# A change to a kernel

A Trainium2 kernel in Tile for eight cores. Each change is traced through the code before it is run; then its result is given, and at the end why.

## The inputs

From the reference program:

~~~python
kernel_name = 'mk_xattn_seq_d1_seqx_r4_088bf2'
~~~

The reference program's inputs, by name, type and shape, before any split over the cores:

~~~text
x: bfloat16 [8, 112, 320]
ctx_2048: bfloat16 [8, 375, 512]
fside_S_0: bfloat16 [112]
L0_xattn_W_q: bfloat16 [320, 320]
L0_xattn_W_k: bfloat16 [512, 320]
L0_xattn_W_v: bfloat16 [512, 320]
L0_xattn_W_k_ip: bfloat16 [512, 320]
L0_xattn_W_v_ip: bfloat16 [512, 320]
L0_xattn_W_out: bfloat16 [320, 320]
L0_xattn_b_out: bfloat16 [320]
~~~

## The kernel

This version passes the check below.

~~~python
import numpy as np
import ml_dtypes
from concourse import mybir
from concourse.libnrt import PhysicalAddress, get_dma_mask_from_physical, logical_to_physical_core_id
BF = mybir.dt.bfloat16
F32 = mybir.dt.float32
ACT = mybir.ActivationFunctionType
ALU = mybir.AluOpType
AX = mybir.AxisListType
ET = mybir.EngineType
S, C, T, E = 112, 320, 375, 512
H, DH, NT = 20, 16, 4
TX = T - NT
TP = 384
TCH = [(0, 128), (128, 128), (256, 115)]
TROW = [128, 128, 119]
COFF = [0, 128, 192]
CORES = ("core_a", "core_b", "hbm")
BANK = 2048
W4 = 4 * S
QP = W4 + 16
OP = 8 * S + 16
OCH = [(0, 0), (64, 64), (192, 0)]
G1H = 8
LO, HI = 1e-15, 1e15
IPLIM = 40.0
GC = 3 * H + H * NT
GOOD = int(np.float32(GC * S + 100).view(np.int32))
def input_shard_spec():
    return {"x": (CORES, None, None), "ctx_2048": (CORES, None, None)}
def _consts():
    m = np.zeros((128, 10), np.float32)
    p = np.arange(128)
    m[:, 0] = 0.25 * ((p // 16) % 2 == 0)
    m[:, 1] = 0.25 * ((p // 16) % 2 == 1)
    m[p, 2 + p // 16] = 1.0
    return m
def kernel(tc, ins, outs):
    nc = tc.nc
    x, ctx, fs = ins["x"], ins["ctx_2048"], ins["fside_S_0"]
    wq, wk, wv = ins["L0_xattn_W_q"], ins["L0_xattn_W_k"], ins["L0_xattn_W_v"]
    wki, wvi, wo, bo = (ins["L0_xattn_W_k_ip"], ins["L0_xattn_W_v_ip"],
                        ins["L0_xattn_W_out"], ins["L0_xattn_b_out"])
    out = outs[0]
    cst_d = nc.inline_tensor(_consts().astype(ml_dtypes.bfloat16), name="cst")
    V, A, P, M = nc.vector, nc.scalar, nc.gpsimd, nc.tensor
    with tc.sbuf_pool(name="sb", bufs=1) as sb, tc.psum_pool(name="ps", bufs=1) as ps:
        def st(shape, dt, name):
            return sb.tile(shape, dt, name=name)
        cnt = [0]
        def pt(bank, shape, dt=F32):
            cnt[0] += 1
            return ps.tile(shape, dt, name=f"ps{cnt[0]}", tag=f"ps{cnt[0]}", offset=bank * BANK)
        cst = st([128, 10], BF, "cst_s")
        hm = st([128, 2], F32, "hm")
        ident = st([128, 128], BF, "ident")
        cx = st([128, 3, E], BF, "cx")
        xs = st([S, C], BF, "xs")
        wqs = st([128, 3, TP], BF, "wqs")
        wos = st([128, 3, C], BF, "wos")
        wks = st([128, 4, TP], BF, "wks")
        wvs = st([128, 4, C], BF, "wvs")
        wkis = st([128, 4, C], BF, "wkis")
        wvis = st([128, 4, C], BF, "wvis")
        fss = st([S, 1], BF, "fss")
        bos = st([1, C], BF, "bos")
        warm = st([128, 512], BF, "warm")
        tiny = st([128, 1], F32, "tiny")
        textT = st([128, 4, TP], BF, "textT")
        xT = st([128, 3, S], BF, "xT")
        qB = st([128, 2, 3, S], BF, "qB")
        kT = st([128, 3, TP], BF, "kT")
        G = st([128, 3, T], BF, "G")
        VA = st([128, 3, H, DH + 1 + NT], BF, "VA")
        ones = st([128, 128], BF, "ones")
        eall = st([128, 3, 3, OP], BF, "eall")
        pall = st([128, 5, 3, QP], BF, "pall")
        kB = st([128, 3, 32], BF, "kB")
        vB = st([128, 3, 80], BF, "vB")
        ipn = st([128, NT], F32, "ipn")
        ipr = st([128, NT], F32, "ipr")
        ipp = st([128, 2, 3, NT], F32, "ipp")
        gw = [st([128, T - i * 128], BF, f"gw{i}") for i in range(2)]
        gm = st([S, GC], BF, "gm")
        cl = st([S, H, 4], F32, "cl")
        bad = st([1, 1], F32, "bad")
        cnts = st([1, GC], F32, "cnts")
        en = [st([S, T], BF, f"en{i}") for i in range(2)]
        mx = st([S, H], F32, "mx")
        ipsq = st([128, 4, NT], BF, "ipsq")
        cm = st([128, H], F32, "cm")
        ipa = st([S, H, NT], F32, "ipa")
        vw = [st([128, C], BF, f"vw{g}") for g in range(2)]
        txt = st([S, H, DH], BF, "txt")
        pip = [st([S, 128], BF, f"pip{g}") for g in range(2)]
        fsf = st([S, 1], F32, "fsf")
        txtT = st([128, 3, S], BF, "txtT")
        pipT = [st([128, S], BF, f"pipT{g}") for g in range(2)]
        mine = st([S, C], BF, "mine")
        r4 = lambda w: w[:, :].rearrange("(c p) f -> p c f", p=128)
        for i, q in ((0, nc.sync), (1, nc.scalar), (2, nc.sync)):
            n = TROW[i]
            q.dma_start(out=cx[0:n, i, :], in_=ctx[0, i * 128:i * 128 + n, :])
        nc.scalar.dma_start(out=wks[:, :, 0:C], in_=r4(wk))
        nc.sync.dma_start(out=xs[:], in_=x[0])
        nc.sync.dma_start(out=cst[:], in_=cst_d[:, :])
        nc.sync.dma_start(out=wqs[:, 0:2, 0:C], in_=wq[0:256, :].rearrange("(c p) f -> p c f", p=128))
        nc.sync.dma_start(out=wqs[64:128, 2, 0:C], in_=wq[256:320, :])
        nc.sync.dma_start(out=wvs[:], in_=r4(wv))
        nc.sync.dma_start(out=wkis[:], in_=r4(wki))
        nc.sync.dma_start(out=wvis[:], in_=r4(wvi))
        nc.sync.dma_start(out=wos[:, 0, :], in_=wo[0:128, :])
        nc.sync.dma_start(out=wos[64:128, 1, :], in_=wo[128:192, :])
        nc.sync.dma_start(out=wos[:, 2, :], in_=wo[192:320, :])
        nc.sync.dma_start(out=fss[:], in_=fs[:].unsqueeze(1))
        nc.sync.dma_start(out=bos[:], in_=bo[:].unsqueeze(0))
        V.memset(warm[:], 0.0)
        V.memset(tiny[:], 1.0)
        P.memset(ident[:], 1.0)
        P.affine_select(ident[:], ident[:], pattern=[[-1, 128]], compare_op=ALU.is_equal, fill=0.0,
                        base=0, channel_multiplier=1)
        P.memset(textT[:, :, T:TP], 0.0)
        for i in range(2):
            P.memset(gw[i][:, 0:128], 1.0)
            P.memset(gw[i][:, 128:TX - i * 128], 2.0)
            P.memset(gw[i][:, TX - i * 128:], 1.0)
        P.memset(wqs[0:64, 2, :], 0.0)
        P.memset(ones[:], 1.0)
        P.memset(cm[:], -0.5)
        P.tensor_copy(hm[:], cst[:, 0:2])
        P.tensor_copy(wqs[:, :, C:], wqs[:, :, 256:C])
        P.tensor_copy(wks[:, :, C:], wks[:, :, 256:C])
        P.memset(VA[:, :, :, DH:DH + 1], 1.0)
        P.memset(eall[:, 0:2, :, 8 * S:], 0.0)
        P.memset(eall[:, 2, :, W4:W4 + 16], 0.0)
        P.memset(vB[:], 0.0)
        P.memset(pall[:, :, :, W4:], 0.0)
        P.memset(wos[0:64, 1, :], 0.0)
        P.memset(pip[0][:], 0.0)
        P.memset(pip[1][:], 0.0)
        P.memset(vw[0][:], 0.0)
        P.memset(vw[1][:], 0.0)
        with tc.manual_schedule(engines={ET.PE, ET.Activation, ET.DVE}):
            A.preload_act_table_set("natural_log_exp_and_others")
            A.activation(tiny[:], tiny[:], ACT.Exp)
            wp = pt(7, [128, 512])
            for _ in range(5):
                M.matmul(wp[:], lhsT=warm[:, 0:128], rhs=warm[:], start=True, stop=True)
            for i in range(3):
                n = TROW[i]
                p = pt(i, [128, 4, 128], BF)
                for c in range(4):
                    M.transpose(p[:, c, 0:n], cx[0:n, i, c * 128:(c + 1) * 128], ident[0:n, 0:n])
                (A.copy if i == 1 else V.tensor_copy)(textT[:, :, i * 128:i * 128 + n], p[:, :, 0:n])
            M.matmul(wp[:], lhsT=warm[:, 0:128], rhs=warm[:], start=True, stop=True)
            def cols(w, c, j):
                return w[:, c, 128 * j:128 * j + 128]
            def kt(j, b):
                p = pt(b, [128, TP])
                for c in range(4):
                    M.matmul(p[:], lhsT=cols(wks, c, j), rhs=textT[:, c, :], start=c == 0, stop=c == 3)
                (V.tensor_copy if j else A.copy)(kT[:, j, :], p[:])
            def gram(i, b):
                o, n = TCH[i]
                p = pt(b, [128, T - o])
                for c in range(4):
                    M.matmul(p[0:n, :], lhsT=textT[:, c, o:o + n], rhs=textT[:, c, o:T], start=c == 0, stop=c == 3)
                if i < 2:
                    V.tensor_tensor(G[0:n, i, o:], p[0:n, :], gw[i][0:n, :], ALU.mult)
                else:
                    V.tensor_copy(G[0:n, i, o:], p[0:n, :])
            def ipnorm():
                n2p = pt(2, [128, NT])
                for c in range(4):
                    M.matmul(n2p[:], lhsT=ones[:], rhs=ipsq[:, c, :], start=c == 0, stop=c == 3)
                V.tensor_scalar(ipn[:], n2p[:], 1e-24, 4.0, ALU.max, ALU.mult)
                P.tensor_tensor(ipr[:], ipn[:], cm[:, 0:NT], ALU.pow)
            def rnd(o, i):
                tt = [0, 0, 1, 1] if (o, i) == (2, 0) else [i] * 4
                p = pt(0, [128, 4, 512])
                rr = range(2, 4) if (o, i) == (2, 2) else range(4)
                for r in rr:
                    M.matmul(p[:, r, 0:2 * S].rearrange("p (e s) -> p e s", e=2),
                             lhsT=kT[32 * r:32 * r + 32, o, tt[r] * 128:tt[r] * 128 + 128],
                             rhs=qB[32 * r:32 * r + 32, :, o, :], start=True, stop=True)
                n = TCH[i][1]
                if o < 2:
                    d = eall[0:n, o, i, 0:8 * S].rearrange("p (r f) -> p r f", r=4)
                elif i == 0:
                    d = eall[0:n, o, 0:2, 0:W4].rearrange("p i (r f) -> p i r f", r=2)
                else:
                    d = eall[0:n, o, i, 0:W4].rearrange("p (r f) -> p r f", r=2)
                v = p[0:n, rr[0]:, 0:2 * S]
                A.activation(d, v.rearrange("p (i r) f -> p i r f", i=2) if (o, i) == (2, 0) else v, ACT.Exp)
            def vproj(i, b):
                o, n = TCH[i]
                p = pt(b, [128, C])
                for c in range(4):
                    M.matmul(p[0:n, :], lhsT=textT[:, c, o:o + n], rhs=wvs[:, c, :], start=c == 0, stop=c == 3)
                V.tensor_copy(VA[0:n, i, :, 0:DH], p[0:n, :].rearrange("p (h d) -> p h d", h=H))
                P.tensor_tensor(VA[0:n, i, :, DH + 1:], G[0:n, i, TX:].unsqueeze(1).broadcast_to([n, H, NT]),
                                ipr[0:n, :].unsqueeze(1).broadcast_to([n, H, NT]), ALU.mult)
            def eT(q, i, n):
                b = (q % 2) * W4
                return eall[0:n, q // 2, i, b:b + W4]
            def y(q, jj):
                oj, nj = TCH[jj]
                p = pt(4 + jj, [128, W4])
                for i in range(jj + 1):
                    n = TCH[i][1]
                    M.matmul(p[0:nj, :], lhsT=G[0:n, i, oj:oj + nj], rhs=eT(q, i, n), start=i == 0, stop=i == jj)
                V.tensor_tensor(pall[0:nj, q, jj, 0:W4], eT(q, jj, nj), p[0:nj, :], ALU.mult)
            def av(q, a, a0):
                for h in range(4):
                    b = (q % 2) * W4 + h * S
                    for i in range(3):
                        n = TCH[i][1]
                        M.matmul(a[:, a0 + h, 0:21], lhsT=eall[0:n, q // 2, i, b:b + 128], rhs=VA[0:n, i, 4 * q + h, :], start=i == 0, stop=i == 2)
            def nn(q, a, a0, ii=(0, 1, 2)):
                for h in range(4):
                    for i in ii:
                        n = TCH[i][1]
                        M.matmul(a[:, a0 + h, 21:22], lhsT=pall[0:n, q, i, h * S:h * S + 128], rhs=ones[0:n, 0:1], start=i == 0, stop=i == 2)
            def ipproj():
                p = pt(7, [128, 2, 3, NT])
                for g, w in ((0, wkis), (1, wvis)):
                    for j in range(3):
                        o = OCH[j][0] if g else COFF[j]
                        for c in range(4):
                            M.matmul(p[:, g, j, :], lhsT=w[:, c, o:o + 128], rhs=textT[:, c, TX:T], start=c == 0, stop=c == 3)
                V.tensor_copy(ipp[:], p[:])
                for j in range(3):
                    for g in range(2):
                        lo = OCH[j][1] if g else 0
                        nh = (128 - lo) // 16
                        c0 = 4 * (OCH[j][0] + lo) // 16
                        d = vB[lo:128, j, c0:c0 + nh * NT] if g else kB[:, j, :]
                        h0 = 2 + lo // 16
                        P.tensor_tensor(
                            d.rearrange("p (h m) -> p h m", m=NT),
                            ipp[lo:128, g, j, :].unsqueeze(1).broadcast_to([128 - lo, nh, NT]),
                            cst[lo:128, h0:h0 + nh].unsqueeze(2).broadcast_to([128 - lo, nh, NT]), ALU.mult)
            def ipscore():
                p = pt(7, [S, H * NT])
                for j in range(3):
                    k0 = 16 if j == 2 else 0
                    for e in range(2):
                        M.matmul(p[:, 32 * j:32 * j + 32 - k0], lhsT=qB[:, e, j, :], rhs=kB[:, j, k0:], start=e == 0, stop=e == 1)
                V.tensor_copy(ipa[:].rearrange("p h m -> p (h m)"), p[:])
                V.tensor_scalar(cl[:], ipa[:], -IPLIM, IPLIM, ALU.max, ALU.min)
                V.tensor_tensor(gm[:, 3 * H:].rearrange("p (h m) -> p h m", m=NT), cl[:], ipa[:], ALU.is_equal)
            def vwmm(g, b):
                h0, nh = (0, G1H) if g == 0 else (G1H, H - G1H)
                p = pt(b, [128, C])
                for j in range(3):
                    M.matmul(p[0:nh * NT, :], lhsT=vB[:, j, h0 * NT:(h0 + nh) * NT], rhs=wos[:, j, :], start=j == 0, stop=j == 2)
                A.copy(vw[g][0:nh * NT, :], p[0:nh * NT, :])
            class Grp:
                def __init__(self, g, h0, nh, a, tag=""):
                    self.g, self.h0, self.nh, self.a = g, h0, nh, a
                    t = lambda name, shape: st(shape, F32, f"{name}{g}{tag}")
                    self.D, self.D2, self.L, self.y, self.dn = (t(k, [S, nh]) for k in ("D", "D2", "L", "y", "dn"))
                    self.cl = t("cl", [S, nh, 2])
                    self.sm = t("sm", [S, nh, NT])
                def bc(self, v):
                    return v.unsqueeze(2).broadcast_to([S, self.nh, NT])
                def dd(self):
                    V.tensor_copy(self.D[:], self.a[0:S, :, DH])
                def rd(self):
                    V.reciprocal(self.dn[:], self.D[:])
                    V.scalar_tensor_tensor(self.D2[:], self.D[:], 1e-24, self.D[:], ALU.mult, ALU.mult)
                def text(self):
                    V.tensor_tensor(txt[:, self.h0:self.h0 + self.nh, :], self.a[0:S, :, 0:DH],
                                    self.dn[:].unsqueeze(2).broadcast_to([S, self.nh, DH]), ALU.mult)
                def rsq(self, h0, nh):
                    A.activation(self.L[:, h0:h0 + nh], self.a[0:S, h0:h0 + nh, 21], ACT.Ln)
                    A.activation(self.y[:, h0:h0 + nh], self.L[:, h0:h0 + nh], ACT.Exp, scale=-0.5)
                def good(self):
                    v = self.a[0:S, :, DH:22:21 - DH]
                    g = gm[:, 3 * self.h0:3 * (self.h0 + self.nh)].rearrange("p (h k) -> p h k", k=3)
                    V.tensor_scalar(self.cl[:], v, LO, HI, ALU.max, ALU.min)
                    V.tensor_tensor(g[:, :, 0:2], self.cl[:], v, ALU.is_equal)
                    V.tensor_tensor(g[:, :, 2], self.cl[:, :, 1], self.D2[:], ALU.is_ge)
                def sem(self):
                    V.tensor_tensor(self.sm[:], self.a[0:S, :, 17:21], self.bc(self.y[:]), ALU.mult)
                def add(self):
                    V.tensor_tensor(self.sm[:], self.sm[:], ipa[:, self.h0:self.h0 + self.nh, :], ALU.add)
                    A.activation(self.sm[:], self.sm[:], ACT.Exp)
                def tot(self):
                    V.tensor_reduce(self.dn[:], self.sm[:], AX.X, ALU.add)
                def inv(self):
                    V.reciprocal(self.dn[:], self.dn[:])
                def prob(self):
                    V.scalar_tensor_tensor(pip[self.g][:, 0:self.nh * NT].rearrange("p (h m) -> p h m", m=NT),
                                           self.sm[:], fsf[:, 0:1], self.bc(self.dn[:]), ALU.mult, ALU.mult)
                def safe_y(self):
                    V.tensor_copy(self.D[:], self.a[0:S, :, DH])
                    V.reciprocal(self.dn[:], self.D[:])
                    V.tensor_tensor(self.L[:], self.a[0:S, :, 21], self.dn[:], ALU.mult)
                    V.tensor_tensor(self.L[:], self.L[:], self.dn[:], ALU.mult)
                    V.tensor_scalar(self.L[:], self.L[:], 1e-24, None, ALU.max)
                    P.tensor_tensor(self.y[:], self.L[:], cm[0:S, 0:self.nh], ALU.pow)
                    V.tensor_tensor(self.y[:], self.y[:], self.dn[:], ALU.mult)
                def safe_add(self):
                    V.tensor_tensor(self.sm[:], self.sm[:], ipa[:, self.h0:self.h0 + self.nh, :], ALU.add)
                    V.tensor_reduce(self.D2[:], self.sm[:], AX.X, ALU.max)
                    V.tensor_tensor(self.sm[:], self.sm[:], self.bc(self.D2[:]), ALU.subtract)
                    A.activation(self.sm[:], self.sm[:], ACT.Exp)
            tf = txt[:].rearrange("p h d -> p (h d)")
            def res(po):
                for k in range(2):
                    f = slice(160 * k, 160 * k + 160)
                    M.matmul(po[k][:], lhsT=ident[0:S, 0:S], rhs=xs[:, f], start=True, stop=False)
                    M.matmul(po[k][:], lhsT=ones[0:1, 0:S], rhs=bos[:, f], start=False, stop=False)
            def acc(po, l, r, stop=False):
                for k in range(2):
                    M.matmul(po[k][:], lhsT=l, rhs=r[:, 160 * k:160 * k + 160], start=False, stop=stop)
            def outT(b, src, dst, eng):
                p = pt(b, [128, len(src), S], BF)
                for j, t in enumerate(src):
                    M.transpose(p[:, j, :], t, ident[0:S, 0:S])
                for j, t in enumerate(dst):
                    eng(t, p[:, j, :])
            V.tensor_tensor(ipsq[:], textT[:, :, TX:T], textT[:, :, TX:T], ALU.mult)
            kt(0, 4)
            p = pt(3, [128, 3, S], BF)
            for j in range(3):
                M.transpose(p[:, j, :], xs[:, COFF[j]:COFF[j] + 128], ident[0:S, 0:S])
            V.tensor_copy(xT[:], p[:])
            gram(2, 5)
            ipnorm()
            q0 = pt(7, [128, S])
            q1 = pt(6, [128, 2, S])
            for j in range(3):
                for k in range(3):
                    M.matmul(q1[:, j - 1, :] if j else q0[:], lhsT=cols(wqs, k, j), rhs=xT[:, k, :],
                             start=k == 0, stop=k == 2)
            for e in range(2):
                V.tensor_scalar(qB[:, e, 0, :], q0[:], hm[:, e:e + 1], None, ALU.mult)
            for e in range(2):
                A.activation(qB[:, e, 1:3, :], q1[:], ACT.Copy, scale=hm[:, e:e + 1])
            gram(0, 4)
            rnd(0, 0)
            gram(1, 7)
            kt(1, 5)
            rnd(0, 1)
            vproj(0, 4)
            kt(2, 6)
            rnd(0, 2)
            vproj(1, 7)
            vproj(2, 5)
            rnd(1, 0)
            y(0, 0), y(0, 2)
            rnd(1, 1)
            ipproj()
            y(0, 1)
            rnd(1, 2)
            y(1, 0), y(1, 2)
            ipscore()
            rnd(2, 0)
            y(1, 1)
            a1 = pt(7, [128, G1H, 22])
            av(0, a1, 0)
            nn(0, a1, 0)
            rnd(2, 2)
            y(2, 0), y(2, 1)
            av(1, a1, 4)
            nn(1, a1, 4)
            g1 = Grp(0, 0, G1H, a1)
            g1.rsq(0, G1H)
            a2 = pt(0, [128, H - G1H, 22])
            g2 = Grp(1, G1H, H - G1H, a2)
            y(2, 2)
            g1.dd()
            g1.rd()
            av(2, a2, 0)
            y(3, 0), y(3, 1)
            nn(2, a2, 0)
            g1.text()
            g1.sem()
            g1.add()
            y(3, 2)
            av(3, a2, 4)
            av(4, a2, 8)
            y(4, 0)
            nn(3, a2, 4)
            g1.tot()
            g1.inv()
            y(4, 1)
            g2.rsq(0, 8)
            g2.dd()
            y(4, 2)
            vwmm(0, 1)
            vwmm(1, 2)
            nn(4, a2, 8)
            V.tensor_copy(fsf[:], fss[:])
            g1.prob()
            g2.rsq(8, 4)
            g2.rd()
            g2.sem()
            g2.text()
            g2.add()
            g2.good()
            g1.good()
            txtp = lambda: outT(4, [tf[:, 0:128], pip[0][:]], [txtT[:, 0, :], pipT[0][:]], A.copy)
            txtq = lambda: outT(5, [tf[:, 64:192], tf[:, 192:320]], [txtT[:, 1, :], txtT[:, 2, :]], A.copy)
            txtp()
            txtq()
            fp = pt(6, [1, GC])
            M.matmul(fp[:], lhsT=ones[0:S, 0:1], rhs=gm[:], start=True, stop=True)
            A.activation(cnts[:], fp[:], ACT.Copy, accum_out=bad[:])
            g2.tot()
            g2.inv()
            g2.prob()
            good = nc.values_load(bad[:].bitcast(mybir.dt.int32), engines=(ET.PE, ET.Activation, ET.DVE, ET.Pool))
            with tc.If(good < GOOD):
                k = 0
                for o in range(3):
                    for r in range(2 if o == 2 else 0, 4):
                        for e in range(2):
                            h = 16 + 2 * (r - 2) + e if o == 2 else 8 * o + 2 * r + e
                            x0 = (2 * (r - 2) + e if o == 2 else 2 * r + e) * S
                            k += 1
                            p = pt(1 + k % 2, [S, T])
                            M.matmul(p[:], lhsT=qB[32 * r:32 * r + 32, e, o, :], rhs=kT[32 * r:32 * r + 32, o, 0:T],
                                     start=True, stop=True)
                            V.tensor_reduce(mx[:, h:h + 1], p[:, 0:TX], AX.X, ALU.max)
                            V.tensor_scalar(mx[:, h:h + 1], mx[:, h:h + 1], -1.0, None, ALU.mult)
                            A.activation(en[k % 2][:], p[:], ACT.Exp, bias=mx[:, h:h + 1])
                            pT = pt(3, [128, 3, S], BF)
                            for i in range(3):
                                c, n = TCH[i]
                                M.transpose(pT[0:n, i, :], en[k % 2][:, c:c + n], ident[0:S, 0:S])
                                V.tensor_copy(eall[0:n, o, i, x0:x0 + S], pT[0:n, i, :])
                b1, b2 = pt(7, [128, G1H, 22]), pt(0, [128, H - G1H, 22])
                s1, s2 = Grp(0, 0, G1H, b1, "s"), Grp(1, G1H, H - G1H, b2, "s")
                for q in range(5):
                    for jj in range(3):
                        y(q, jj)
                    av(q, b2 if q > 1 else b1, 4 * q - (G1H if q > 1 else 0))
                    nn(q, b2 if q > 1 else b1, 4 * q - (G1H if q > 1 else 0))
                for g in (s1, s2):
                    g.safe_y()
                    g.text()
                    g.sem()
                    g.safe_add()
                    g.tot()
                    g.inv()
                    g.prob()
                txtp()
                txtq()
            po = [pt(k, [S, 160]) for k in (1, 3)]
            res(po)
            for j in range(3):
                acc(po, txtT[:, j, :], wos[:, j, :])
            acc(po, pipT[0][:], vw[0][:])
            outT(7, [pip[1][:]], [pipT[1][:]], V.tensor_copy)
            acc(po, pipT[1][:], vw[1][:], stop=True)
            A.copy(mine[:, 0:160], po[0][:])
            V.tensor_copy(mine[:, 160:320], po[1][:])
        every = st([S, 7, C], BF, "every")
        P.memset(every[:], 0.0)
        nc.scalar.dma_start(out=out[0], in_=mine[:])
        with tc.collective(replica_groups=[list(range(8))], shared_outs=[every[:]], sems=1) as cc:
            (recv,) = cc.sems
            for arm in tc.SwitchCoreId([ET.Pool]):
                me, node = arm.logical % 8, arm.node_id_4
                phys = [logical_to_physical_core_id(arm.logical - me + r, node) for r in range(8)]
                mask = [get_dma_mask_from_physical(f, phys[0]) for f in phys]
                if me:
                    root = PhysicalAddress.from_phys(phys[0], node_id=node)
                    cc.remote_dma(every[:, me - 1, :], mine[:], remote_sem=recv, pid=root.pnc, routing_id=root.rid,
                                  dma_engine_mask=mask[me])
                else:
                    cc.wait_entry_barrier(synchronizes=[every[:]])
                    cc.wait_inc(recv, sum(m.bit_count() for m in mask[1:]), acquire=[every[:]])
        nc.sync.dma_start(out=out[1:8].rearrange("b s c -> s b c"), in_=every[:])
~~~

## The check

Each version is built for the chip and then run in the instruction-level simulator with its race detector on. The run must end, and the outputs must be finite and agree with the reference within bounds. A version can fail by a data race, a semaphore race, a deadlock, NaN or inf, wrong values, a read of memory that it has not written, or a refusal by the build. The simulator fills memory that was never written with NaN and refuses most reads of bytes that still belong to an earlier tile. Tile gives a tile its slot at its first write; tiles of one tag take their slots in the order in which the code first writes them, while other ready work may be reordered; a deadlock over slots is found when the kernel is built.

## Change 1, to the kernel above

~~~diff
--- before.py
+++ after.py
@@ -97,6 +97,7 @@
         txtT = st([128, 3, S], BF, "txtT")
         pipT = [st([128, S], BF, f"pipT{g}") for g in range(2)]
         mine = st([S, C], BF, "mine")
+        safe = st([S, C], BF, "safe")
         r4 = lambda w: w[:, :].rearrange("(c p) f -> p c f", p=128)
         for i, q in ((0, nc.sync), (1, nc.scalar), (2, nc.sync)):
             n = TROW[i]
@@ -412,6 +413,18 @@
             g2.tot()
             g2.inv()
             g2.prob()
+            def proj():
+                po = [pt(k, [S, 160]) for k in (1, 3)]
+                res(po)
+                for j in range(3):
+                    acc(po, txtT[:, j, :], wos[:, j, :])
+                acc(po, pipT[0][:], vw[0][:])
+                outT(7, [pip[1][:]], [pipT[1][:]], V.tensor_copy)
+                acc(po, pipT[1][:], vw[1][:], stop=True)
+                return po
+            po = proj()
+            A.copy(mine[:, 0:160], po[0][:])
+            V.tensor_copy(mine[:, 160:320], po[1][:])
             good = nc.values_load(bad[:].bitcast(mybir.dt.int32), engines=(ET.PE, ET.Activation, ET.DVE, ET.Pool))
             with tc.If(good < GOOD):
                 k = 0
@@ -449,18 +462,13 @@
                     g.prob()
                 txtp()
                 txtq()
-            po = [pt(k, [S, 160]) for k in (1, 3)]
-            res(po)
-            for j in range(3):
-                acc(po, txtT[:, j, :], wos[:, j, :])
-            acc(po, pipT[0][:], vw[0][:])
-            outT(7, [pip[1][:]], [pipT[1][:]], V.tensor_copy)
-            acc(po, pipT[1][:], vw[1][:], stop=True)
-            A.copy(mine[:, 0:160], po[0][:])
-            V.tensor_copy(mine[:, 160:320], po[1][:])
+                po = proj()
+                for k in range(2):
+                    V.tensor_copy(safe[:, 160 * k:160 * k + 160], po[k][:])
+                P.tensor_copy(mine[:], safe[:])
         every = st([S, 7, C], BF, "every")
         P.memset(every[:], 0.0)
-        nc.scalar.dma_start(out=out[0], in_=mine[:])
+        nc.sync.dma_start(out=out[0], in_=mine[:])
         with tc.collective(replica_groups=[list(range(8))], shared_outs=[every[:]], sems=1) as cc:
             (recv,) = cc.sems
             for arm in tc.SwitchCoreId([ET.Pool]):
~~~

### Trace

1. The hunks in order.
 - Hunk 1 adds the SBUF tile `safe`, shape [S, C] bf16 = [112, 320], under its own name in pool `sb`.
 - Hunk 2 defines `proj()`, calls it before `values_load`, and writes `mine` from banks 1 and 3 by ScalarE and VectorE. `proj()` also uses bank 7 through `outT`.
 - Hunk 3 removes the projection after the If. It calls `proj()` again inside the If, copies `po` to `safe` on VectorE, then `safe` to `mine` on Pool.
 - Hunk 3 also moves the `out[0]` DMA from the scalar queue to the sync queue.

2. Space for `safe`. A row is 320 × 2 = 640 bytes. The largest tiles are `eall` (9 × 912 × 2 = 16416 bytes) and `pall` (15 × 464 × 2 = 13920 bytes). `every` is 4480 bytes, and the weights and text tiles run to about 3 KB each or less. The whole stays far under the roughly 208 KiB that the Trainium skill gives as usable per partition. Closed.

3. Names in `proj()`. It uses `pt`, `res`, `acc`, `outT`, `txtT`, `pipT`, `pip`, `vw` and `wos`, all defined above. `po` inside is local and is returned. `cnt` grows at each `pt` call, so the second call makes new tags, not second tiles of the first tags. The outer `k` is an integer counter in the If. The loop `for k in range(2)` rebinds it only after its last use.

4. First call, inputs. `txtT[:, 0, :]` and `pipT[0]` come from `txtp()`, and `txtT[:, 1:3, :]` from `txtq()`, both before the call. `pip[1]` is written by `g2.prob()` over 12 × 4 = 48 columns, and the other 80 hold zero from `P.memset(pip[1][:], 0.0)`. `vw[0]` and `vw[1]` are zeroed and then partly filled by `vwmm`. `xs` and `bos` are loaded at the top. Every operand therefore has a writer under that name before its first read.

5. Are banks 1, 3 and 7 free at the first call?
 - Bank 1 was last held by `vwmm(0, 1)`, whose only reader is `A.copy(vw[0]...)`, issued earlier.
 - Bank 3 was last part of the four-bank tile of `rnd(2, 2)`, read by its Exp, issued earlier.
 - Bank 7 held `a1`. Its last readers are `g1.text`, `g1.sem` and `g1.good`, all above `txtp()`.
 - `a2` is in bank 0, and `fp` is in bank 6.
 No earlier tile has an accessor after the new one's first write, so the in-order engine streams contain no slot cycle. Tile orders the reuse by its dependencies.

6. Accumulation in the first call. For k = 0, `res` runs the identity matmul with `start=True` in bank 1, then the bias without start. For k = 1 the same runs in bank 3. Next come three `acc` pairs, one for `pipT[0]`, then the transpose in bank 7, and a last pair with `stop=True`. The Trainium skill says a first matmul clears written bits only in its own 2 KiB bank and the quadrants it writes. Output rows are 160 × 4 = 640 bytes, so each fits one bank. The bank 7 transpose cannot clear the bits of banks 1 or 3.

7. Evacuation. `A.copy(mine[:, 0:160], po[0][:])` reads bank 1 and `V.tensor_copy(mine[:, 160:320], po[1][:])` reads bank 3. The banks differ, so these two copies cannot collide. The destination halves are disjoint and cover all 320 columns. This gives a full `mine` on the path that skips the If.

8. `values_load` now follows the projection in program order. `bad` is written by `A.activation(cnts[:], fp[:], ... accum_out=bad[:])` and nothing in `proj()` touches it. The branch value is unchanged.

9. The If body's banks after the first call.
 - Heads alternate `pt(1 + k % 2)`: the first has k = 1, bank 2, the second k = 2, bank 1, and the twentieth k = 20, bank 1. Bank 1's earlier holder is `po[0]`, already copied by ScalarE. Bank 2's is `vwmm(1, 2)`, already copied.
 - `pT` takes bank 3 after `po[1]` was copied.
 - `b1` takes bank 7 after the transpose tile was read by `V.tensor_copy` into `pipT[1]`. `b2` takes bank 0 after `a2`.
 - `y` uses banks 4, 5 and 6, whose earlier holders were all read before the If.

10. Can the If overwrite inputs that the first projection still reads? `txt`, `pip`, `txtT` and `pipT` are rewritten in the body. Their earlier readers are PE transposes and matmuls and ScalarE copies issued before the branch. Tile tracks write-after-read, and the tile names are the same. No unordered write arises from the printed lines.

11. Second call. `txtp()` and `txtq()` refresh `txtT` and `pipT[0]`; `s2.prob()` has refreshed `pip[1]`. The call claims bank 1 after the last head's tile, bank 3 after the last `pT`, and bank 7 after `b1`, last read by `s1.text` and `s1.sem`. `start=True` in `res` overwrites anything left. The results are the corrected projection.

12. The body's new copies. `V.tensor_copy(safe[:, 160 * k:...], po[k][:])` for k = 0 and 1 fills columns 0:160 and 160:320. `P.tensor_copy(mine[:], safe[:])` has SBUF on both sides. This matters because the Trainium skill bars GpSimd from PSUM, and the detour through `safe` respects that. Pool is in the `engines` tuple of `values_load` and already runs `safe_y`'s pow in the same body. `safe` is first written and only read inside the body, like the `Grp(..., "s")` tiles. The Pool write of `mine` follows the ScalarE and VectorE writes through a tracked write-after-write.

13. Consumers of `mine`. On the skipped path the writers are ScalarE and VectorE; on the taken path the last writer is Pool. Could the sync DMA, whose engine did not take the branch, read early or wait for an increment that a skipped body never makes? Tile treats the If as one unit and generates all semaphores. The kernel already has a sync DMA after the If that depends on Pool work, the one reading `every[:]` after `P.memset(every[:], 0.0)`, so Pool's count must hold its meaning on both paths. How the builder balances the skipped body is not printed. `cc.remote_dma` runs on Pool and also needs the ScalarE and VectorE writes, which Tile tracks as reads of `mine`.

14. The DMA queue. A plain bf16 SBUF-to-DRAM copy is legal from SP, and the Trainium skill puts SP and ACT both on hardware descriptor generation. `out[0]` and `out[1:8]` are disjoint, so no order between the two is needed.

15. On inputs that need the safe path, the Pool copy replaces all 112 × 320 elements of `mine`. On ordinary inputs the values match the old path. `safe` holds bf16, so the last copy rounds nothing further.

16. Weighing. No certain fault was found. The riskiest access is the read of `mine` by the sync DMA and the remote DMA after a conditional Pool write. It is closed by Tile's tracking of `mine` through `P.tensor_copy(mine[:], safe[:])` and the full write before the branch. The remaining doubt is the builder's handling of that conditional writer for an engine outside the If. The forecast is a pass.

Verdict before the run: it passes the check (chance of passing: 82 in 100).

### Result

The version passed the check.

## Why change 1 passed

A near version deadlocked:

~~~text
concourse.bass_interp.DeadlockException: Deadlock detected!
Tile ps54_682 (needed by I-683, InstMatmult from kernel.py::445) is waiting for a slot of tag 'ps54' (without tag= or offset=, a tile's tag is its name) of pool 'ps' (bufs=1); live tiles on the bytes of that tag's free slots: ps51_650.
If tiles on the same bytes must be live at the same time, give one of them other bytes, for example with offset= or a larger ring window.
Core 0, ins I-684, InstTensorCopy from kernel.py::446 deadlocked waiting for instruction I-683, InstMatmult from kernel.py::445 to complete in instruction I-684
[cut]
~~~

From that version to this one:

~~~diff
--- before.py
+++ after.py
@@ -414,6 +414,6 @@
             g2.inv()
             g2.prob()
-            po = [pt(k, [S, 160]) for k in (1, 3)]
             def proj():
+                po = [pt(k, [S, 160]) for k in (1, 3)]
                 res(po)
                 for j in range(3):
@@ -422,5 +422,6 @@
                 outT(7, [pip[1][:]], [pipT[1][:]], V.tensor_copy)
                 acc(po, pipT[1][:], vw[1][:], stop=True)
-            proj()
+                return po
+            po = proj()
             A.copy(mine[:, 0:160], po[0][:])
             V.tensor_copy(mine[:, 160:320], po[1][:])
@@ -462,5 +463,5 @@
                 txtp()
                 txtq()
-                proj()
+                po = proj()
                 for k in range(2):
                     V.tensor_copy(safe[:, 160 * k:160 * k + 160], po[k][:])
~~~

The place most easily broken is the lifetime of banks 1 and 3. In this version `po = [pt(k, [S, 160]) for k in (1, 3)]` stands inside `proj()`, so each call makes two new tiles. The first pair has its last accessors at `A.copy(mine[:, 0:160], po[0][:])` and `V.tensor_copy(mine[:, 160:320], po[1][:])`, ahead of the If; the heads can then take those banks, and the second call takes them back later.

In the near version the pair was made once, and `proj()` inside the If wrote it again. Its release therefore came after the second use. Counting `pt` calls gives `fp` as ps49, the pair as ps50 and ps51, the `outT` tile as ps52, the first head's score tile (bank 2) as ps53, and `pT = pt(3, [128, 3, S], BF)` as ps54. The message names ps54 waiting for bytes held by ps51, which is `po[1]` in bank 3. The transpose into `pT` precedes the second `proj()` on the same in-order engine, so the wait cannot end. Bank 1 would meet `po[0]` at the second head (not run).

The deciding rule has two parts. The message shows that a tile cannot get its slot while another tile on the same bytes is live, and Tile releases a tile only after all of its accessors.

On a chip. No chip run of this version is shown, and a pass in the simulator leaves that open.

The trace in hindsight. The forecast was right. Step 9 decided it, resting on step 3: "The second call makes new tags, not second tiles of the first tags" in substance, so `po[0]` and `po[1]` are finished before heads reuse banks 1 and 3. One detail in step 10 is false: it counts ScalarE copies among the readers of `txt`, `pip`, `txtT` and `pipT`. The `A.copy` calls made through `outT` read PSUM and write `txtT` and `pipT[0]`, so the readers of those four are TensorE transposes and matmuls alone. Its conclusion does not turn on this. Step 16 ranked the conditional Pool write of `mine` as riskiest, while the near run shows the PSUM lifetime to be the delicate point. Step 13 rested on builder behaviour that is not printed. The pass settles its doubt for the simulator only along the branch taken, which no output shows.

To carry over. When a projection is factored into a helper called both before and inside an If, check whether its fixed-offset PSUM tiles are made per call or once. A pair made once, written before the If and used again inside it, stays live until the If ends, and a tile that the body first writes on the same banks then cannot get a slot.
